# A change to a kernel

A Trainium2 kernel in raw Bass. Each change is traced through the code before it is run; then its result is given, and at the end why.

## The inputs

The reference program's inputs, by name, type and shape:

~~~text
x: float32 [4, 256, 64, 64]
L0_conv_wb: float32 [32, 512]
L0_conv_bb: float32 [32]
L0_conv_wc: float32 [32, 512]
L0_conv_bc: float32 [32]
L0_conv_wd: float32 [256, 512]
L0_conv_bd: float32 [256]
L0_conv_alpha: float32 []
L1_conv_w3: float32 [256, 1, 3, 3]
L1_conv_b3: float32 [256]
L1_conv_w5: float32 [256, 1, 5, 5]
L1_conv_b5: float32 [256]
L1_conv_w7: float32 [256, 1, 7, 7]
L1_conv_b7: float32 [256]
L1_conv_w_pw: float32 [256, 768]
L1_conv_b_pw: float32 [256]
L1_conv_w_a1: float32 [64, 256]
L1_conv_b_a1: float32 [64]
L1_conv_w_a2: float32 [3, 64]
L1_conv_b_a2: float32 [3]
~~~

## The kernel

This version passes the check below. Parts that the changes do not touch are left out, as marked.

~~~python
from contextlib import ExitStack
import numpy as np
import concourse.bass as bass
from concourse import mybir
F32, F16 = mybir.dt.float32, mybir.dt.float16
ALU = mybir.AluOpType
ACT = mybir.ActivationFunctionType
X, XY = mybir.AxisListType.X, mybir.AxisListType.XY
B, C, H, W = 4, 256, 64, 64
N = H * W
P = 128
CT = C // P
C8 = C // 8
KT = 2 * CT
GN_GROUP = 8
CHUNK = 512
NCH = N // CHUNK
KEYT = N // P
NB = CHUNK // P
ROWS = CHUNK // W
GC, WIN, TO = 8, 16, 10
TAPS = 7
NT = -(-H // TO)
NG = C // GC
SEG = 2 * TAPS
ULEN = SEG * 16 + 16
MO = TO * GC
GN_MAX = 182.0
XS = 16.0
WS = 2048.0
MAXROW = 32768.0
QK_TOP = 4096.0
P_TOP = 512.0
DV_SHIFT = 2.0 ** -8
DV_SCALE = XS * WS * DV_SHIFT
KW = 256.0
EPS = 1e-5
def build(nc, x, wall, w7, wpw, wa1, wa2, cols, rows, consts, out):
    ctx = ExitStack()
    with ctx:
        def sb(name, shape, dt=F32):
            return ctx.enter_context(nc.sbuf_tensor(name, shape, dt))
        def sem(name):
            return ctx.enter_context(nc.semaphore(name))
        x1w = nc.dram_tensor("x1w", [B, C, WIN, NT, W], F32)
        kern = nc.dram_tensor("kern", [C, ULEN], F16)
        scal_in = nc.dram_tensor("scal_in", [B, GC, NG, 2], F32)
        scal_out = nc.dram_tensor("scal_out", [B, GC, NG, 2], F32)
        cst_all = sb("cst_all", [P, 2 * P + NT + GC])
        ident, gmat = cst_all[:, 0:P], cst_all[:, P:2 * P]
        cst = cst_all[:, 2 * P:]
        identh = sb("identh", [P, P], F16)
        maskc = sb("maskc", [P, GC], F16)
        ones = sb("ones", [P, P])
        wh = sb("wh", [P, KT, C + 2 * C8], F16)
        wl = sb("wl", [P, KT, C + 2 * C8], F16)
        w7s = sb("w7s", [P, CT, 3, 49])
        wpws = sb("wpws", [P, 3 * CT, C])
        wa1s = sb("wa1s", [P, CT, 64])
        wa2s = sb("wa2s", [64, 3])
        col = sb("col", [P, 12])
        row = sb("row", [P, 64 + 3 + 1 + 49])
        BD, BPW, DWB, BBC, BA1 = 0, 2, 4, 10, 11
        bbrow, ba2r, alpha, cnt = row[:, 0:64], row[:, 64:67], row[:, 67:68], row[:, 68:117]
        small = sb("small", [P, 16])
        escale = sb("escale", [P, 1])
        lnp = sb("lnp", [P, 1])
        epst = sb("epst", [P, 1])
        qk_scale = sb("qk_scale", [64, 1])
        qk_bias = sb("qk_bias", [64, 1])
        vdesc = sb("vdesc", [P, CT])
        xin = sb("xin", [P, 2, CT, CHUNK])
        st0 = sb("st0", [P, B, NCH, CT, 6])
        me0 = sb("me0", [P, B * CT, 2])
        gn0 = sb("gn0", [P, 8, B * CT])
        gnp = sb("gnp", [P, B, CT, 4])
        hx = sb("hx", [P, CT, ROWS + 2, W])
        gcur = sb("gcur", [P, CT, 2])
        pairs = [sb(f"pairs_{o}", [P, CT, (ROWS + 1) * W]) for o in ("sum", "max")]
        threes = [sb(f"threes_{o}", [P, CT, ROWS, W + 2]) for o in ("sum", "max")]
        pooled = [sb(f"pooled_{o}", [P, CT, CHUNK]) for o in ("sum", "max")]
        cath = sb("cath", [P, KT, N], F16)
        catl = sb("catl", [P, KT, N], F16)
        vh = sb("vh", [P, KEYT, C + 2], F16)
        vl = sb("vl", [P, KEYT, C], F16)
        bq = sb("bq", [P, N], F16)
        ck = sb("ck", [P, N], F16)
        qk32 = sb("qk32", [64, CHUNK])
        pbuf = sb("pbuf", [P, 4, 2 * CHUNK])
        p32 = [pbuf[:, i, 0:CHUNK] for i in range(4)]
# ... lines 91 to 93 left out
        NW = C + 2 * C8
        wraw = flatp[:, 0:KT * NW].rearrange("p (k n) -> p k n", k=KT)
        wabs = flatp[:, KT * NW:2 * KT * NW].rearrange("p (k n) -> p k n", k=KT)
# ... lines 97 to 130 left out
        bank = [ctx.enter_context(nc.psum_tensor(f"bank{i}", [P, CHUNK], F32)) for i in range(8)]
# ... lines 132 to 135 left out
        s_part = sem("waits_parted")
        s_zero = sem("scratch_pads_zeroed")
        s_set = sem("setup_chain")
        s_setp = sem("setup_product_ready")
        s_seta = sem("setup_activation_ready")
        s_xin = [sem("stat_chunk_loaded_even"), sem("stat_chunk_loaded_odd")]
        s_xfree = sem("stat_chunk_free")
        s_poolset = sem("pool_setup")
        s_hx = [sem("halo_rows_loaded"), sem("halo_rows_loaded_odd")]
        s_high = sem("first_pools_high_ready")
        s_maxlow = sem("first_pools_max_low_ready")
        s_norm = sem("halo_rows_normalised")
        s_maxp = sem("pooled_maxima_ready")
        s_maxc = sem("pooled_maxima_chain")
        s_gcur = sem("pool_scalars_copied")
        s_pool = sem("pool_chain")
        s_cat = sem("pooled_rows_ready")
        s_qkps = sem("query_key_product_ready")
        s_qk32 = sem("query_key_scaled")
        s_qkh = sem("query_key_high_ready")
        s_qk = sem("query_key_low_ready")
        s_vps = sem("value_product_ready")
        s_vhi = sem("value_high_ready")
        s_vlo = sem("value_low_ready")
        s_mps = sem("max_scores_ready")
        s_mfree = sem("max_scores_reduced")
# ... lines 162 to 195 left out
        ts, ds = bass.ts, bass.ds
        def part(eng):
            eng.sem_inc(s_part, 1)
        def chain(eng, s, start, parted=False):
            def link(ins):
                link.count += 1
                ins.then_inc(s, 1)
                eng.wait_ge(s, start + link.count)
                if parted:
                    part(eng)
            link.count = 0
            return link
        N_SUM, N_MAX = 7, 3
# ... lines 209 to 214 left out
        U_LOADS_POOL = 6
        U_LOADS = WIN + 2 - U_LOADS_POOL
        Y_STORES = NT
        SP_STORES = 4
        POOL_STORES = Y_STORES - SP_STORES
        MAXSTEPS = NB * NCH
        xv = x.rearrange("b (t p) n -> b p t n", p=P)
        def first_image(eng, body):
            body(0, 0, 1, 0)
            with eng.Fori(0, NCH // 2 - 1) as h:
                body(h, 1, 0, 0)
                body(h + 1, 0, 0, 0)
            body(NCH // 2 - 1, 1, 0, 1)
        def stat_chunk(pair, odd, image):
            k = (B - 1) * odd + image - 1
            return k % 2, (B - 1) * pair + k // 2 + 1 + NCH // 2, 2 * (B - 1) * pair + k + 1 + NCH
        def beside(layer1, b, feature_chunk):
            chunks = iter(range(NCH))
            layer1(b, lambda: feature_chunk(b + 1, next(chunks)))
            for j in chunks:
                feature_chunk(b + 1, j)
        def nothing():
            pass
        def windows(link, eng, op, kind, first, last, hx=hx, between=nothing):
            n = ROWS + 2 - first - last
            two = pairs[kind][:, :, 0:(n - 1) * W].rearrange("p t (r w) -> p t r w", w=W)
            cols2 = pairs[kind][:, :, 0:ROWS * (W + 1)].rearrange("p t (r w) -> p t r w", w=W + 1)
            three = threes[kind]
            inner = three[:, :, :, 1:W + 1]
            link(eng.tensor_tensor(two, hx[:, :, 0:n - 1, :], hx[:, :, 1:n, :], op))
            between()
            if first:
                link(eng.tensor_copy(inner[:, :, 0, :], two[:, :, 0, :]))
            if last:
                link(eng.tensor_copy(inner[:, :, ROWS - 1, :], two[:, :, n - 2, :]))
            link(eng.tensor_tensor(inner[:, :, first:first + n - 2, :], two[:, :, 0:n - 2, :], hx[:, :, 2:n, :], op))
            between()
            link(eng.tensor_tensor(cols2, three[:, :, :, 0:W + 1], three[:, :, :, 1:W + 2], op))
            between()
            ins = eng.tensor_tensor(pooled[kind][:].rearrange("p t (r w) -> p t r w", w=W),
                                    cols2[:, :, :, 0:W], three[:, :, :, 2:W + 2], op)
            if kind == 0:
                link(ins)
            return ins
        def load_kernels(eng, some, s_loaded):
            for k in some:
                eng.dma_start(vker[k::WIN].rearrange("c g q j -> c g (q j)"),
                              bass.AP(kern, WIN - 1 - k, [[ULEN, GC], [GC * ULEN, NG], [1, SEG * 16]]))\
                    .then_inc(s_loaded, 16)
        def store_y(eng, b, gi, u, some, s_stored):
            eng.wait_ge(s_y, 2 + b * NG + gi + 1)
            for t in some:
                m = min(TO, H - TO * t)
                eng.dma_start(bass.AP(out.tensor, b * (C * N) + gi * (GC * N) + t * TO * W,
                                      [[W, m], [N, GC], [1, W]]),
                              yo[0:m * GC, u, t, :]).then_inc(s_stored[u], 16)
        @block.vector
        def _(dve):
            V = nc.vector
            link = chain(dve, s_set, 0)
            V.memset(lnp[:], float(np.log(P_TOP))).then_inc(s_pv, 4)
            V.memset(epst[:], EPS).then_inc(s_xfree, 2)
            V.memset(m2[:], 0.0).then_inc(s_vlo, 4)
            V.memset(mx[:], 0.0).then_inc(s_mfree, 2)
            V.memset(uker[:], 0.0).then_inc(s_cv, 2)
            V.memset(nmax[:], 0.0).then_inc(s_y, 2)
            link(V.memset(zeros, 0.0))
            hops["zeros"] = link.count
            link(V.memset(ones[:], 1.0))
            link(V.memset(threes[1][:], -3.0e38))
            link(V.memset(ck[96:98, :], MAXROW))
            link(V.memset(vh[:, :, C:C + 1], 1.0))
            def image_statistics(b0, b1):
                for b in range(b0, b1):
                    for t in range(CT):
                        link(V.bn_aggr(me0[:, b * CT + t, :], st0[:, b, :, t, :]))
                some = slice(b0 * CT, b1 * CT)
                link(V.tensor_tensor(gn0[:, 0, some], me0[:, some, 0], me0[:, some, 0], ALU.mult))
                link(V.tensor_tensor(me0[:, some, 1], me0[:, some, 1], gn0[:, 0, some], ALU.add))
                hops["me0", b0] = link.count
# ... lines 295 to 308 left out
                link(V.tensor_scalar(flat[:, :, 2], r0, small[:, 8:9], 1.0, ALU.mult, ALU.add))
                link(V.scalar_tensor_tensor(gn0[:, 6, some], mean0, small[:, 8:9], r0, ALU.mult, ALU.mult))
                for t in range(CT):
                    link(V.tensor_scalar(gnp[:, b0:b1, t, 3],
                                         gn0[:, 6, some].rearrange("p (b t) -> p t b", t=CT)[:, t, :],
                                         -1.0, small[:, 9 + t:10 + t], ALU.mult, ALU.add))
            with dve.Fori(0, NCH // 2) as h:
                for u in range(2):
                    dve.wait_ge(s_xin[u], 16 * (h + 1))
                    for t in range(CT):
                        ins = V.bn_stats(st0[:, 0, h * 2 + u, t, :], xin[:, u, t, :])
                    ins.then_inc(s_xfree, 1)
            dve.wait_ge(s_xfree, 2 + NCH)
            dve.wait_ge(s_load, 16 * 3)
            link(V.tensor_scalar(small[:, 8:9], alpha, -1.0, 1.0, ALU.mult, ALU.add))
            link(V.tensor_scalar(small[:, 9:11], col[:, BD:BD + CT], alpha, None, ALU.mult))
            image_statistics(0, 1)
            dve.wait_ge(s_setp, 1)
            image_scalars(0, 1, 1)
            def set_up_weights():
                dve.wait_ge(s_wload, 16)
                link(V.tensor_copy(identh[:], ident))
                link(V.tensor_copy(maskc[:], cst[:, NT:NT + GC]))
                link(V.scalar_tensor_tensor(wabs, wraw, -1.0, wraw, ALU.mult, ALU.max))
                hops["wabs"] = link.count
                dve.wait_ge(s_setp, 2)
                link(V.tensor_scalar(wtot, bank[0][:, 0:C + 2 * C8], 1e-30, None, ALU.max))
                hops["wtot"] = link.count
                for i in range(2):
                    span = wtot[:, C + i * C8:C + (i + 1) * C8]
                    link(V.tensor_reduce(small[:, i:i + 1], span, X, ALU.max))
                    link(V.tensor_scalar(span, span, 0.0, small[:, i:i + 1], ALU.mult, ALU.add))
                    link(V.tensor_reduce(small[:, 2 + i:3 + i], bbrow[:, i * C8:(i + 1) * C8], X, ALU.max,
                                         apply_absolute_value=True))
                    link(V.scalar_tensor_tensor(small[:, 4 + i:5 + i], small[:, i:i + 1], GN_MAX,
                                                small[:, 2 + i:3 + i], ALU.mult, ALU.add))
                    link(V.reciprocal(small[:, 6 + i:7 + i], small[:, 4 + i:5 + i]))
                    q = slice(i * C8, (i + 1) * C8)
                    link(V.scalar_tensor_tensor(qk_scale[q], small[q, i:i + 1], QK_TOP / (XS * WS),
                                                small[q, 6 + i:7 + i], ALU.mult, ALU.mult))
                    link(V.scalar_tensor_tensor(qk_bias[q], col[q, BBC:BBC + 1], QK_TOP,
                                                small[q, 6 + i:7 + i], ALU.mult, ALU.mult))
                link(V.scalar_tensor_tensor(escale[:], small[:, 4:5], QK_TOP ** -2, small[:, 5:6],
                                            ALU.mult, ALU.mult))
                link(V.reciprocal(wscale, wtot))
                for k in range(KT):
                    link(V.scalar_tensor_tensor(wabs[:, k, :], wraw[:, k, :], WS / 9.0 if k < CT else WS,
                                                wscale, ALU.mult, ALU.mult))
                link(V.tensor_copy(wh[:], wabs))
                link(V.tensor_tensor(wl[:], wabs, wh[:], ALU.subtract))
                hops["weights"] = link.count
                dve.wait_ge(s_setp, 3)
                link(V.tensor_scalar(vdesc[:], bank[1][:, 0:CT], alpha, 1.0 / DV_SCALE, ALU.mult, ALU.mult))
                hops["vdesc"] = link.count
            def pool_maxima(b, q, first, last, between):
                n = b * NCH + q
                dve.wait_ge(s_norm, CT * (n + 1))
                dve.wait_ge(s_cat, n)
                link = chain(dve, s_maxc, n * N_MAX + 2 * b + (0 if first else 1))
                windows(link, V, ALU.max, 1, first, last, between=between).then_inc(s_maxp, 1)
                assert link.count == N_MAX + first + last, link.count
            def feature_chunk(b, j):
                dve.wait_ge(s_qkh, b * NCH + j + 1)
                V.tensor_tensor(bq[32:64, ts(j, CHUNK)], qk32[0:32], bq[0:32, ts(j, CHUNK)], ALU.subtract)
                V.tensor_tensor(ck[64:96, ts(j, CHUNK)], qk32[32:64], ck[32:64, ts(j, CHUNK)],
                                ALU.subtract).then_inc(s_qk, 1)
                for u in range(4):
                    dve.wait_ge(s_vhi, b * KEYT + j * 4 + u + 1)
                    V.scalar_tensor_tensor(vl[:, j * 4 + u, :], bank[1 + u][:, 0:C], DV_SHIFT,
                                           vh[:, j * 4 + u, 0:C], ALU.mult, ALU.subtract)\
                        .then_inc(s_vlo, 1)
            def first_chunk(pair, odd, first, last):
                q = pair * 2 + odd
                dve.wait_ge(s_norm, CT * (q + 1))
                if not first:
                    dve.wait_ge(s_high, 2 * q)
                    dve.wait_ge(s_maxlow, q)
                windows(chain(dve, s_maxc, q * N_MAX + 1 - first), V, ALU.max, 1, first, last, hxs[odd])\
                    .then_inc(s_maxp, 1)
                def statistics(image):
                    u, loads, _ = stat_chunk(pair, odd, image)
                    dve.wait_ge(s_xin[u], 16 * loads)
                    for t in range(CT):
                        ins = V.bn_stats(st0[:, image, q, t, :], xin[:, u, t, :])
                    ins.then_inc(s_xfree, 1)
                statistics(1)
                dve.wait_ge(s_maxp, q + 1)
                dve.wait_ge(s_high, 2 * q + 1)
                V.tensor_tensor(catl[:, CT:KT, ts(q, CHUNK)], pooled[1][:], cath[:, CT:KT, ts(q, CHUNK)],
                                ALU.subtract).then_inc(s_maxlow, 1)
                if not first:
                    feature_chunk(0, q - 1)
                for image in range(2, B):
                    statistics(image)
                if first:
                    set_up_weights()
            def max_step(n, dst, e):
                dve.wait_ge(s_mps, n + 1)
                V.tensor_reduce(dst, aux[e][:], X, ALU.max).then_inc(s_mfree, 1)
            def max_pass(b):
                with dve.Fori(0, NB) as nb:
                    for c in range(NCH):
                        max_step(b * N // 16 + nb * NCH + c, mx[:, nb, c:c + 1], c % 2)
            def max_finish(r):
                dve.wait_ge(s_mfree, 2 + MAXSTEPS * (r + 1))
                dve.wait_ge(s_mrow, r)
                V.tensor_reduce(nmax[:], mx[:], X, ALU.max, negate=True).then_inc(s_mchain, 1)
                dve.wait_ge(s_mchain, 2 * r + 1)
                V.tensor_scalar(m2[:, :, 0], nmax[:], 1.0 / MAXROW, None, ALU.mult).then_inc(s_mchain, 1)
                dve.wait_ge(s_mchain, 2 * r + 2)
                V.scalar_tensor_tensor(m2[:, :, 1], nmax[:], 1.0 / MAXROW, m2[:, :, 0], ALU.mult, ALU.subtract)\
                    .then_inc(s_m2, 1)
            def low_part(s, i):
                dve.wait_ge(s_exp, s + 1)
                V.tensor_tensor(pl[i], p32[i], ph[i], ALU.subtract).then_inc(s_lo, 1)
            def finish(b, g, r, between=nothing):
                dve.wait_ge(s_xr, 16 * (r + 1))
                for t in range(CT):
# ... lines 427 to 454 left out
                def next_low():
                    s = next(step)
                    low_part(s0 + s, s % 4)
# ... lines 458 to 477 left out
            def attention(b, pool_next):
                max_finish(b * NCH)
                for u in range(2):
                    low_part(b * NCH * KEYT + u, u)
                group(b, 0, False, True, pool_next)
                with dve.Fori(1, NCH - 1) as g:
                    group(b, g, True, True, pool_next)
                group(b, NCH - 1, True, False, pool_next)
                finish(b, NCH - 1, b * NCH + NCH - 1)
            def layer1(b, between):
                link = chain(dve, s_l1, b * N_L1)
                T, S, M, A, SUB = V.tensor_tensor, V.scalar_tensor_tensor, ALU.mult, ALU.add, ALU.subtract
                def cols(a, n=1):
                    return l1[:, a:a + n]
# ... lines 492 to 536 left out
                def hid(a):
                    return l1[0:64, a:a + 1]
# ... lines 539 to 584 left out
            def convolution(b, with_max):
# ... lines 586 to 591 left out
                def prepare(gi, u, loads):
                    n = b * NG + gi
                    dve.wait_ge(s_xw[u], 16 * (b * (NG // 2) + loads))
                    dve.wait_ge(s_xgh, n)
                    dve.wait_ge(s_xgl, n)
                    V.scalar_tensor_tensor(xg[:], xw[:, u], sin[:, gi, 0:1],
                                           mrow[:, gi, :].unsqueeze(2).broadcast_to([P, NT, W]),
                                           ALU.subtract, ALU.mult).then_inc(s_xg, 1)
                    dve.wait_ge(s_cv, n + 1)
                    V.tensor_tensor(tmat[:, u], vker[:, gi, :, 0:TO].unsqueeze(3).broadcast_to([P, SEG, TO, GC]),
                                    maskc[:].unsqueeze(1).unsqueeze(1).broadcast_to([P, SEG, TO, GC]),
                                    ALU.mult).then_inc(s_tm, 1)
                    dve.wait_ge(s_xgh, n + 1)
                    V.tensor_tensor(xgl[:, u], xg[:], xgh[:, u], ALU.subtract).then_inc(s_xgl, 1)
                mxs = mx[:].rearrange("p n c -> p (n c)")
                def maxima(gi, u):
                    if with_max:
                        max_step((b + 1) * NCH * MAXSTEPS + gi, mxs[:, ds(gi, 1)], u)
# ... lines 610 to 612 left out
                    maxima(h * 2, 0)
                    prepare(h * 2 + 2, 0, h + 2)
                    maxima(h * 2 + 1, 1)
                prepare(NG - 1, 1, NG // 2)
                maxima(NG - 2, 0)
                maxima(NG - 1, 1)
            first_image(dve, first_chunk)
            feature_chunk(0, NCH - 1)
            dve.wait_ge(s_xfree, 2 + B * NCH)
            image_statistics(1, B)
            max_pass(0)
            dve.wait_ge(s_setp, 4)
            image_scalars(1, B, 2)
            dve.wait_ge(s_lload, 16 * 4)
            with dve.Fori(0, B - 1) as b:
# ... lines 628 to 634 left out
        def _(act):
            A = nc.scalar.activation
            def feature_chunk(b, j):
                cs = ts(j, CHUNK)
                act.wait_ge(s_qkps, b * NCH + j + 1)
                act.wait_ge(s_qk, b * NCH + j)
                A(qk32[:], bank[0][0:64, :], ACT.Identity, bias=qk_bias[:], scale=qk_scale[:]).then_inc(s_qk32, 1)
                act.wait_ge(s_qk32, b * NCH + j + 1)
                A(bq[0:32, cs], qk32[0:32], ACT.Copy)
                A(bq[64:96, cs], qk32[0:32], ACT.Copy)
                A(ck[0:32, cs], qk32[32:64], ACT.Copy)
                A(ck[32:64, cs], qk32[32:64], ACT.Copy).then_inc(s_qkh, 1)
                for u in range(4):
                    act.wait_ge(s_vps, b * KEYT + j * 4 + u + 1)
                    A(vh[:, j * 4 + u, 0:C], bank[1 + u][:, 0:C], ACT.Copy, scale=DV_SHIFT).then_inc(s_vhi, 1)
            def normalise(pair, odd, first, last):
                act.wait_ge(s_hx[odd], 16 * CT * (pair + 1))
                for t in range(CT):
                    rowsx = hxs[odd][:, t, 0:ROWS + 2 - first - last, :]
                    A(rowsx, rowsx, ACT.Identity, bias=gnp[:, 0, t, 1:2], scale=gnp[:, 0, t, 0:1]).then_inc(s_norm, 1)
            def first_chunk(pair, odd, first, last):
                q = pair * 2 + odd
                if first:
                    normalise(0, 0, 1, 0)
                if not last:
                    normalise(pair + odd, 1 - odd, 0, 0)
                act.wait_ge(s_maxp, q + 1)
                A(cath[:, CT:KT, ts(q, CHUNK)], pooled[1][:], ACT.Copy).then_inc(s_high, 1)
                if not first:
                    feature_chunk(0, q - 1)
                act.wait_ge(s_pool, N_SUM0 * (q + 1) + 1 + last)
                A(cath[:, 0:CT, ts(q, CHUNK)], pooled[0][:], ACT.Copy).then_inc(s_high, 1)
            def exp_step(s, i):
                act.wait_ge(s_st, s + 1)
                act.wait_ge(s_pv, s + 1)
                A(ph[i], sT[i % 2][:], ACT.Exp, bias=lnp[:], scale=escale[:])
                A(p32[i], sT[i % 2][:], ACT.Exp, bias=lnp[:], scale=escale[:]).then_inc(s_exp, 1)
            def store_rows(r, g):
                act.wait_ge(s_mrow, r + 1)
                A(bq[96:98, ts(g, CHUNK)], aux[0][96:98, :], ACT.Copy).then_inc(s_rows, 1)
# ... lines 675 to 691 left out
            def attention(b):
                store_rows(b * NCH, 0)
                for u in range(2):
                    exp_step(b * NCH * KEYT + u, u)
                with act.Fori(0, NCH - 1) as g:
                    group(b, g, True)
                group(b, NCH - 1, False)
            def layer1(b, between):
                c0 = b * N_L1
                between()
                between()
                act.wait_ge(s_l1, c0 + hops["var"])
                A(l1[:, 12:14], l1[:, 10:12], ACT.Sqrt, bias=epst[:]).then_inc(s_l1a, 1)
                between()
                between()
                act.wait_ge(s_l1, c0 + hops["hid"])
                A(l1[0:64, 34:35], l1[0:64, 33:34], ACT.Exp).then_inc(s_l1a, 1)
                between()
                act.wait_ge(s_l1, c0 + hops["logits"])
                A(l1[:, 44:47], l1[:, 40:43], ACT.Exp, bias=l1[:, 43:44]).then_inc(s_l1a, 1)
                between()
                act.wait_ge(s_l1, c0 + hops["wk"])
                uk = uker[:, :, 0:SEG * 16].rearrange("p t (q j) -> p t q j", j=16)[:, :, :, 9:16]
                for t in range(CT):
                    ins = A(uk[:, t, 0:TAPS], wk[:, t, :].rearrange("p (d e) -> p d e", e=7), ACT.Copy)
                ins.then_inc(s_l1a, 1)
            def high_part(b, gi, u):
                n = b * NG + gi
                act.wait_ge(s_xg, n + 1)
                act.wait_ge(s_cv, n + 1)
                A(xgh[:, u], xg[:], ACT.Copy).then_inc(s_xgh, 1)
            def evacuate(b, gi, h, u):
                n = b * NG + gi
                act.wait_ge(s_cv, 2 + n + 1)
                act.wait_ge(s_out[u], 16 * SP_STORES * (b * (NG // 2) + h))
                act.wait_ge(s_outp[u], 16 * POOL_STORES * (b * (NG // 2) + h))
                A(yo[:, u], acc[u][0:MO, 0:NT * W].rearrange("p (t w) -> p t w", w=W), ACT.Identity,
                  bias=sout[:, gi, 1:2], scale=sout[:, gi, 0:1]).then_inc(s_y, 1)
            def convolution(b):
                act.wait_ge(s_uld, 16 * U_LOADS * (b + 1))
                for u in range(2):
                    high_part(b, u, u)
                with act.Fori(0, NG // 2 - 1) as h:
                    for u in range(2):
                        evacuate(b, h * 2 + u, h, u)
                        high_part(b, h * 2 + u + 2, u)
                for u in range(2):
                    evacuate(b, NG - 2 + u, NG // 2 - 1, u)
            def deviations(b0, b1):
                act.wait_ge(s_set, hops["var0", b0])
                some = slice(b0 * CT, b1 * CT)
                A(gn0[:, 4, some], gn0[:, 3, some], ACT.Sqrt, bias=epst[:]).then_inc(s_seta, 1)
# ... lines 744 to 757 left out
        def _(pe):
            MM = nc.tensor.matmul
            NW = C + 2 * C8
            def product3(out_ap, stat, mov, start, stop):
                terms = [(s, m) for sh, sl, mh, ml in zip(*stat, *mov) for s, m in ((sh, mh), (sh, ml), (sl, mh))]
                for i, (s, m) in enumerate(terms):
                    ins = MM(out_ap, s, m, start=start and i == 0, stop=stop and i == len(terms) - 1)
                return ins
            def feature_chunk(b, j, first=False):
                after_attention = not first and j == 0
                if after_attention:
                    pe.wait_ge(s_on, NB * NCH * b)
                cs = ts(j, CHUNK)
                pe.wait_ge(s_cat, b * NCH + j + 1)
                if first:
                    pe.wait_ge(s_maxlow, j + 1)
                pe.wait_ge(s_qk32, b * NCH + j)
                ks = range(KT)
                product3(bank[0][0:64, :], ([wh[:, k, C:NW] for k in ks], [wl[:, k, C:NW] for k in ks]),
                         ([cath[:, k, cs] for k in ks], [catl[:, k, cs] for k in ks]), True, True)\
                    .then_inc(s_qkps, 1)
                for u in range(4):
                    if after_attention and u == 3:
                        pe.wait_ge(s_exp, NCH * KEYT * b)
                    pe.wait_ge(s_vlo, b * KEYT + j * 4 + u + 1)
                    tc = ts(j * 4 + u, P)
                    product3(bank[1 + u][:, 0:C], ([cath[:, k, tc] for k in ks], [catl[:, k, tc] for k in ks]),
                             ([wh[:, k, 0:C] for k in ks], [wl[:, k, 0:C] for k in ks]), True, True)\
                        .then_inc(s_vps, 1)
            def max_block(n, q, k, e):
                pe.wait_ge(s_mfree, n + 1)
                MM(aux[e][:], bq[0:96, q], ck[0:96, k], start=True, stop=True).then_inc(s_mps, 1)
            def max_pass(b):
                with pe.Fori(0, NB) as nb:
                    for c in range(NCH):
                        max_block(b * NCH * MAXSTEPS + nb * NCH + c, ts(nb, P), ts(c, CHUNK), c % 2)
            def turn_maxima(r):
                pe.wait_ge(s_m2, r + 1)
                for nb in range(NB):
                    ins = MM(aux[0][96:98, nb * P:(nb + 1) * P], m2[:, nb, :], identh[:], start=True, stop=True)
                ins.then_inc(s_mrow, 1)
            def scores(g, t, i):
                MM(sT[i % 2][:], ck[0:98, ts(t, P)], bq[0:98, ts(g, CHUNK)], start=True, stop=True).then_inc(s_st, 1)
            def group(b, g, with_finish, with_next, first_group):
                r = b * NCH + g
# ... lines 803 to 848 left out
            def turn_sums(r, groups):
                pe.wait_ge(s_on, NB * (r + 1))
                pe.wait_ge(s_mfree, 2 + MAXSTEPS * groups)
                for t in range(CT):
                    for nb in range(NB):
                        ins = nc.tensor.transpose(aux[t][:, nb * P:(nb + 1) * P], onorm[:, nb, t * P:(t + 1) * P],
                                                  ident)
                    ins.then_inc(s_turn, 1)
            def attention(b):
                pe.wait_ge(s_mfree, 2 + MAXSTEPS * (b * NCH + 1))
                turn_maxima(b * NCH)
                pe.wait_ge(s_vlo, 4 + KEYT * (b + 1))
                pe.wait_ge(s_y, 2 + NG * b)
                pe.wait_ge(s_rows, b * NCH + 1)
                for u in range(2):
                    scores(0, u, u)
                group(b, 0, False, True, True)
                with pe.Fori(1, NCH - 1) as g:
                    group(b, g, True, True, False)
                group(b, NCH - 1, True, False, False)
                turn_sums(b * NCH + NCH - 1, b * NCH + NCH)
            def layer1(b, between):
                c0 = b * N_L1
                between()
                between()
                pe.wait_ge(s_exp, NCH * KEYT * (b + 1))
                pe.wait_ge(s_l1, c0 + hops["me"])
                MM(tiny[:, 0:4], gmat, l1[:, 0:4], start=True, stop=True).then_inc(s_l1p, 1)
                between()
                pe.wait_ge(s_l1, c0 + hops["mean_k"])
                for o in range(CT):
                    for i in range(3 * CT):
                        k, t = i // CT, i % CT
                        ins = MM(tiny[:, 8 + o:9 + o], wpws[:, i, o * P:(o + 1) * P],
                                 l1[:, 24 + t * 3 + k:25 + t * 3 + k], start=(i == 0), stop=(i == 3 * CT - 1))
                ins.then_inc(s_l1p, 1)
                between()
                pe.wait_ge(s_l1, c0 + hops["g"])
                for o in range(CT):
                    ins = MM(tiny[0:64, 16:17], wa1s[:, o, :], l1[:, 30 + o:31 + o], start=(o == 0), stop=(o == CT - 1))
                ins.then_inc(s_l1p, 1)
                between()
                pe.wait_ge(s_l1, c0 + hops["hbc"])
                MM(tiny[:, 24:27], hbc[:], wa2s[:], start=True, stop=True).then_inc(s_l1p, 1)
# ... lines 893 to 919 left out
            def group_means(b0, b1):
                pe.wait_ge(s_set, hops["me0", b0])
                MM(tiny[:, 2 * b0 * CT:2 * b1 * CT], gmat, me0[:, b0 * CT:b1 * CT].rearrange("p i v -> p (i v)"),
                   start=True, stop=True).then_inc(s_setp, 1)
            group_means(0, 1)
            pe.wait_ge(s_set, hops["wabs"])
            for k in range(KT):
                ins = MM(bank[0][:, 0:NW], ones[:], wabs[:, k, :], start=(k == 0), stop=(k == KT - 1))
            ins.then_inc(s_setp, 1)
            pe.wait_ge(s_set, hops["wtot"])
            for t in range(CT):
                ins = MM(bank[1][:, t:t + 1], wtot[0:1, t * P:(t + 1) * P], ones[0:1, 0:1], start=True, stop=True)
            ins.then_inc(s_setp, 1)
            pe.wait_ge(s_set, hops["vdesc"])
            with pe.Fori(0, NCH) as j:
                feature_chunk(0, j, True)
            group_means(1, B)
            pe.wait_ge(s_qk, NCH)
            max_pass(0)
            with pe.Fori(0, B - 1) as b:
                attention(b)
# ... lines 941 to 946 left out
        def _(pool):
            G = nc.gpsimd
            def pools(b, q, first, last):
                n = b * NCH + q
                nrow = ROWS + 2 - first - last
                pool.wait_ge(s_hx[0], 16 * CT * (n + 1 - NCH // 2))
                part(pool)
                for t in range(CT):
                    rowsx = hx[:, t, 0:nrow, :]
                    G.tensor_scalar(rowsx, rowsx, gcur[:, t, 0:1], gcur[:, t, 1:2], ALU.mult, ALU.add)\
                        .then_inc(s_norm, 1)
                pool.wait_ge(s_norm, CT * (n + 1))
                part(pool)
                link = chain(pool, s_pool, NCH * N_SUM0 + (n - NCH) * N_SUM + 2 * b + (0 if first else 1),
                             parted=True)
                windows(link, G, ALU.add, 0, first, last)
                def split(kind):
                    dst_h, dst_l = (c[:, kind * CT:(kind + 1) * CT, ts(q, CHUNK)] for c in (cath, catl))
                    link(G.tensor_copy(dst_h, pooled[kind][:]))
                    return G.tensor_tensor(dst_l, pooled[kind][:], dst_h, ALU.subtract)
                link(split(0))
                pool.wait_ge(s_maxp, n + 1)
                part(pool)
                split(1).then_inc(s_cat, 1)
                pool.wait_ge(s_cat, n + 1)
                part(pool)
                assert link.count == N_SUM + first + last, link.count
            def image(b):
                G.tensor_copy(gcur[:], gnp[:, b, :, 0:2]).then_inc(s_gcur, 1)
                pool.wait_ge(s_gcur, b)
                part(pool)
                pools(b, 0, 1, 0)
                with pool.Fori(1, NCH - 1) as q:
                    pools(b, q, 0, 0)
                pools(b, NCH - 1, 0, 1)
            G.memset(threes[0][:], 0.0).then_inc(s_poolset, 1)
            pool.wait_ge(s_poolset, 1)
            def first_chunk(pair, odd, first, last):
                q = pair * 2 + odd
                pool.wait_ge(s_norm, CT * (q + 1))
                part(pool)
                windows(chain(pool, s_pool, q * N_SUM0 + 1 - first, parted=True), G, ALU.add, 0, first, last,
                        hxs[odd])
                pool.wait_ge(s_high, 2 * q + 2)
                part(pool)
                G.tensor_tensor(catl[:, 0:CT, ts(q, CHUNK)], pooled[0][:], cath[:, 0:CT, ts(q, CHUNK)],
                                ALU.subtract).then_inc(s_cat, 1)
                pool.wait_ge(s_cat, q + 1)
                part(pool)
            first_image(pool, first_chunk)
            pool.wait_ge(s_set, hops["gnp", 1])
            def stores_of(b):
                pool.wait_ge(s_usto, 16 * 5 * (b + 1))
                part(pool)
                load_kernels(pool, range(WIN - U_LOADS_POOL, WIN), s_uldp)
                with pool.Fori(0, NG // 2) as h:
                    for u in range(2):
                        store_y(pool, b, h * 2 + u, u, range(SP_STORES, Y_STORES), s_outp)
            with pool.Fori(1, B) as b:
                pool.wait_ge(s_vps, b * KEYT)
                part(pool)
                image(b)
                stores_of(b - 1)
            stores_of(B - 1)
        @block.sync
        def _(sp):
            with sp.Fori(0, NCH // 2) as h:
                for u in range(2):
                    sp.wait_ge(s_xfree, h * 2 + u + 1)
                    sp.dma_start(xin[:, u], xv[0, :, :, ts(h * 2 + u, CHUNK)]).then_inc(s_xin[u], 16)
            sp.dma_start(cst_all[:], consts).then_inc(s_load, 16)
            for dst, src in ((col[:], cols), (row[:], rows)):
                sp.dma_start(dst, src).then_inc(s_load, 16)
            def halo_rows(b, q, hx, s_loaded):
                r0 = max(0, ROWS * q - 1) if isinstance(q, int) else ROWS * q - 1
                n = ROWS + 1 if isinstance(q, int) and q in (0, NCH - 1) else ROWS + 2
                for t in range(CT):
                    sp.dma_start(hx[:, t, 0:n, :].rearrange("p r w -> p (r w)"),
                                 xv[b, :, t, ds(r0 * W, n * W)]).then_inc(s_loaded, 16)
            halo_rows(0, 0, hxs[0], s_hx[0])
            halo_rows(0, 1, hxs[1], s_hx[1])
            sp.dma_start(wraw, wall).then_inc(s_wload, 16)
            def first_chunk(pair, odd):
                q = pair * 2 + odd
                for image in range(1, B):
                    u, _, chunks = stat_chunk(pair, odd, image)
                    sp.wait_ge(s_xfree, chunks)
                    sp.dma_start(xin[:, u], xv[image, :, :, ts(q, CHUNK)]).then_inc(s_xin[u], 16)
                sp.wait_ge(s_cat, q + 1)
                sp.wait_ge(s_maxp, q + 1)
                if isinstance(q, int) and q + 2 >= NCH:
                    return
                halo_rows(0, q + 2, hxs[odd], s_hx[odd])
# ... lines 1040 to 1053 left out
            def halo_load(b, q):
                sp.wait_ge(s_cat, b * NCH + q)
                halo_rows(b, q, hx, s_hx[0])
            def store_x1(b, g):
                sp.wait_ge(s_x1, (b * NCH + g + 1) * CT)
                for t, a, z in pieces[g]:
                    k = a + 3 - TO * t
                    for ct in range(CT):
                        sp.dma_start(bass.AP(x1w, b * (NT * C * WIN * W) + (ct * P * WIN * NT + k * NT + t) * W,
                                             [[WIN * NT * W, P], [NT * W, z - a], [1, W]]),
                                     x1c[:, ct, (a - ROWS * g) * W:(z - ROWS * g) * W]).then_inc(s_x1o, 16)
                sp.wait_ge(s_x1o, 16 * (stores[NCH] * b + stores[g + 1]))
                part(sp)
            def attention(b, pool_next):
                for g in range(NCH):
                    if pool_next:
                        halo_load(b + 1, g)
                    if g:
                        store_x1(b, g - 1)
                    sp.dma_start(xin[:, 0], xv[b, :, :, ts(g, CHUNK)]).then_inc(s_xr, 16)
                store_x1(b, NCH - 1)
            def window_load(b, gi, u):
                sp.dma_start(xw[:, u], bass.AP(x1w, b * (NT * C * WIN * W) + gi * (GC * WIN * NT * W),
                                               [[NT * W, P], [W, NT], [1, W]])).then_inc(s_xw[u], 16)
            def layer1(b):
                for u in range(2):
                    window_load(b, u, u)
                sp.wait_ge(s_l1, N_L1 * b + hops["svec"])
                part(sp)
                sp.wait_ge(s_uld, 16 * U_LOADS * b)
                part(sp)
                sp.wait_ge(s_uldp, 16 * U_LOADS_POOL * b)
                part(sp)
                for dst, v in ((scal_in, 0), (scal_out, 2)):
                    for t in range(CT):
                        sp.dma_start(bass.AP(dst, b * (GC * NG * 2) + t * (NG // CT) * 2,
                                             [[2, NG // CT], [NG * 2, GC], [1, 2]]),
                                     svec[:, t, v:v + 2]).then_inc(s_usto, 16)
                sp.wait_ge(s_l1, N_L1 * (b + 1))
                part(sp)
                sp.dma_start(bass.AP(kern, 0, [[ULEN, P], [P * ULEN, CT], [1, ULEN]]), uker[:])\
                    .then_inc(s_usto, 16)
                sp.wait_ge(s_usto, 16 * 5 * (b + 1))
                load_kernels(sp, range(WIN - U_LOADS_POOL), s_uld)
                sp.dma_start(sin[:].rearrange("p g v -> p (g v)"),
                             bass.AP(scal_in, b * (GC * NG * 2), [[NG * 2, GC], [0, WIN], [1, NG * 2]]))\
                    .then_inc(s_uld, 16)
                sp.dma_start(sout[:].rearrange("p g v -> p (g v)"),
                             bass.AP(scal_out, b * (GC * NG * 2), [[0, TO], [NG * 2, GC], [1, NG * 2]]))\
                    .then_inc(s_uld, 16)
            def convolution(b):
                def next_load(gi, u):
                    sp.wait_ge(s_xg, b * NG + gi + 1)
                    window_load(b, gi + 2, u)
                next_load(0, 0)
                with sp.Fori(0, NG // 2 - 2) as h:
                    for u in range(2):
                        next_load(h * 2 + u + 1, 1 - u)
                        store_y(sp, b, h * 2 + u, u, range(SP_STORES), s_out)
                next_load(NG - 3, 1)
                for gi in range(NG - 4, NG):
                    store_y(sp, b, gi, gi % 2, range(SP_STORES), s_out)
            sp.wait_ge(s_zero, 16 * 4 * B)
            sp.wait_ge(s_xfree, 2 + B * NCH)
            with sp.Fori(0, B - 1) as b:
                attention(b, True)
                layer1(b)
                convolution(b)
            attention(B - 1, False)
            layer1(B - 1)
# ... lines 1124 to 1127 left out
def kernel(**inputs):
# ... lines 1129 to 1131 left out
    def tiles(w):
        return np.ascontiguousarray(w.reshape(-1, P, w.shape[-1]).transpose(1, 0, 2))
    def vec(v):
        v = v.reshape(-1)
        if v.size < P:
            return np.pad(v, (0, P - v.size)).reshape(P, 1)
        return np.ascontiguousarray(v.reshape(-1, P).T)
    def kernel7(w):
        e = (TAPS - w.shape[-1]) // 2
        w = np.pad(w[:, 0], ((0, 0), (e, e), (e, e)))
        return np.ascontiguousarray(w.transpose(0, 2, 1)[:, :, ::-1]).reshape(C, 49)
# ... lines 1143 to 1168 left out
    aps = [nc.dram_tensor(k, v.shape, mybir.dt.from_np(v.dtype), kind="ExternalInput").ap()
           for k, v in arrays.items()]
    out = nc.dram_tensor("out", [B, C, N], F32, kind="ExternalOutput").ap()
# ... lines 1172 to 1175 left out
~~~

## The check

Each version is built for the chip and then run in the instruction-level simulator with its race detector on. The run must end, and the outputs must be finite and agree with the reference within bounds. A version can fail by a data race, a semaphore race, a deadlock, NaN or inf, wrong values, a read of memory that it has not written, or a refusal by the build. The simulator fills memory that was never written with NaN and refuses most reads of bytes that still belong to an earlier tile.

## Change 1, to the kernel above

~~~diff
--- before.py
+++ after.py
@@ -52,8 +52,9 @@
         identh = sb("identh", [P, P], F16)
         maskc = sb("maskc", [P, GC], F16)
         ones = sb("ones", [P, P])
-        wh = sb("wh", [P, KT, C + 2 * C8], F16)
-        wl = sb("wl", [P, KT, C + 2 * C8], F16)
+        wh = sb("wh", [P, KT, C], F16)
+        wl = sb("wl", [P, KT, C], F16)
+        wqk = sb("wqk", [P, KT, 4 * C8], F16)
         w7s = sb("w7s", [P, CT, 3, 49])
         wpws = sb("wpws", [P, 3 * CT, C])
         wa1s = sb("wa1s", [P, CT, 64])
@@ -66,7 +67,7 @@
         escale = sb("escale", [P, 1])
         lnp = sb("lnp", [P, 1])
         epst = sb("epst", [P, 1])
-        qk_scale = sb("qk_scale", [64, 1])
+        qk_scale = sb("qk_scale", [P, 1])
         qk_bias = sb("qk_bias", [64, 1])
         vdesc = sb("vdesc", [P, CT])
         xin = sb("xin", [P, 2, CT, CHUNK])
@@ -81,6 +82,7 @@
         pooled = [sb(f"pooled_{o}", [P, CT, CHUNK]) for o in ("sum", "max")]
         cath = sb("cath", [P, KT, N], F16)
         catl = sb("catl", [P, KT, N], F16)
+        x0 = cath[:].rearrange("p k n -> p (k n)").bitcast(F32).rearrange("p (h t n) -> p h t n", h=NCH // 2, t=CT)
         vh = sb("vh", [P, KEYT, C + 2], F16)
         vl = sb("vl", [P, KEYT, C], F16)
         bq = sb("bq", [P, N], F16)
@@ -139,6 +141,7 @@
         s_setp = sem("setup_product_ready")
         s_seta = sem("setup_activation_ready")
         s_xin = [sem("stat_chunk_loaded_even"), sem("stat_chunk_loaded_odd")]
+        s_x0 = [sem(f"first_image_quarter_{h}_loaded") for h in range(NCH // 2)]
         s_xfree = sem("stat_chunk_free")
         s_poolset = sem("pool_setup")
         s_hx = [sem("halo_rows_loaded"), sem("halo_rows_loaded_odd")]
@@ -152,6 +155,7 @@
         s_cat = sem("pooled_rows_ready")
         s_qkps = sem("query_key_product_ready")
         s_qk32 = sem("query_key_scaled")
+        s_qkadd = sem("query_key_complete")
         s_qkh = sem("query_key_high_ready")
         s_qk = sem("query_key_low_ready")
         s_vps = sem("value_product_ready")
@@ -227,7 +231,7 @@
             body(NCH // 2 - 1, 1, 0, 1)
         def stat_chunk(pair, odd, image):
             k = (B - 1) * odd + image - 1
-            return k % 2, (B - 1) * pair + k // 2 + 1 + NCH // 2, 2 * (B - 1) * pair + k + 1 + NCH
+            return k % 2, (B - 1) * pair + k // 2 + 1, 2 * (B - 1) * pair + k + 1
         def beside(layer1, b, feature_chunk):
             chunks = iter(range(NCH))
             layer1(b, lambda: feature_chunk(b + 1, next(chunks)))
@@ -281,9 +285,6 @@
             link(V.memset(zeros, 0.0))
             hops["zeros"] = link.count
             link(V.memset(ones[:], 1.0))
-            link(V.memset(threes[1][:], -3.0e38))
-            link(V.memset(ck[96:98, :], MAXROW))
-            link(V.memset(vh[:, :, C:C + 1], 1.0))
             def image_statistics(b0, b1):
                 for b in range(b0, b1):
                     for t in range(CT):
@@ -312,13 +313,12 @@
                     link(V.tensor_scalar(gnp[:, b0:b1, t, 3],
                                          gn0[:, 6, some].rearrange("p (b t) -> p t b", t=CT)[:, t, :],
                                          -1.0, small[:, 9 + t:10 + t], ALU.mult, ALU.add))
-            with dve.Fori(0, NCH // 2) as h:
+            for h in range(NCH // 2):
+                dve.wait_ge(s_x0[h], 16)
                 for u in range(2):
-                    dve.wait_ge(s_xin[u], 16 * (h + 1))
                     for t in range(CT):
-                        ins = V.bn_stats(st0[:, 0, h * 2 + u, t, :], xin[:, u, t, :])
-                    ins.then_inc(s_xfree, 1)
-            dve.wait_ge(s_xfree, 2 + NCH)
+                        ins = V.bn_stats(st0[:, 0, h * 2 + u, t, :], x0[:, h, t, u * CHUNK:(u + 1) * CHUNK])
+                link(ins)
             dve.wait_ge(s_load, 16 * 3)
             link(V.tensor_scalar(small[:, 8:9], alpha, -1.0, 1.0, ALU.mult, ALU.add))
             link(V.tensor_scalar(small[:, 9:11], col[:, BD:BD + CT], alpha, None, ALU.mult))
@@ -344,8 +344,9 @@
                                                 small[:, 2 + i:3 + i], ALU.mult, ALU.add))
                     link(V.reciprocal(small[:, 6 + i:7 + i], small[:, 4 + i:5 + i]))
                     q = slice(i * C8, (i + 1) * C8)
-                    link(V.scalar_tensor_tensor(qk_scale[q], small[q, i:i + 1], QK_TOP / (XS * WS),
-                                                small[q, 6 + i:7 + i], ALU.mult, ALU.mult))
+                    for half in (q, slice(2 * C8 + i * C8, 2 * C8 + (i + 1) * C8)):
+                        link(V.scalar_tensor_tensor(qk_scale[half], small[half, i:i + 1], QK_TOP / (XS * WS),
+                                                    small[half, 6 + i:7 + i], ALU.mult, ALU.mult))
                     link(V.scalar_tensor_tensor(qk_bias[q], col[q, BBC:BBC + 1], QK_TOP,
                                                 small[q, 6 + i:7 + i], ALU.mult, ALU.mult))
                 link(V.scalar_tensor_tensor(escale[:], small[:, 4:5], QK_TOP ** -2, small[:, 5:6],
@@ -354,8 +355,10 @@
                 for k in range(KT):
                     link(V.scalar_tensor_tensor(wabs[:, k, :], wraw[:, k, :], WS / 9.0 if k < CT else WS,
                                                 wscale, ALU.mult, ALU.mult))
-                link(V.tensor_copy(wh[:], wabs))
-                link(V.tensor_tensor(wl[:], wabs, wh[:], ALU.subtract))
+                for high, low, span in ((wh[:], wl[:], wabs[:, :, 0:C]),
+                                        (wqk[:, :, 0:2 * C8], wqk[:, :, 2 * C8:], wabs[:, :, C:])):
+                    link(V.tensor_copy(high, span))
+                    link(V.tensor_tensor(low, span, high, ALU.subtract))
                 hops["weights"] = link.count
                 dve.wait_ge(s_setp, 3)
                 link(V.tensor_scalar(vdesc[:], bank[1][:, 0:CT], alpha, 1.0 / DV_SCALE, ALU.mult, ALU.mult))
@@ -367,7 +370,11 @@
                 link = chain(dve, s_maxc, n * N_MAX + 2 * b + (0 if first else 1))
                 windows(link, V, ALU.max, 1, first, last, between=between).then_inc(s_maxp, 1)
                 assert link.count == N_MAX + first + last, link.count
-            def feature_chunk(b, j):
+            def feature_chunk(b, j, between=nothing):
+                dve.wait_ge(s_qk32, b * NCH + j + 1)
+                V.scalar_tensor_tensor(qk32[:], bank[0][64:128, :], qk_scale[64:128, :], qk32[:],
+                                       ALU.mult, ALU.add).then_inc(s_qkadd, 1)
+                between()
                 dve.wait_ge(s_qkh, b * NCH + j + 1)
                 V.tensor_tensor(bq[32:64, ts(j, CHUNK)], qk32[0:32], bq[0:32, ts(j, CHUNK)], ALU.subtract)
                 V.tensor_tensor(ck[64:96, ts(j, CHUNK)], qk32[32:64], ck[32:64, ts(j, CHUNK)],
@@ -396,10 +403,11 @@
                 dve.wait_ge(s_high, 2 * q + 1)
                 V.tensor_tensor(catl[:, CT:KT, ts(q, CHUNK)], pooled[1][:], cath[:, CT:KT, ts(q, CHUNK)],
                                 ALU.subtract).then_inc(s_maxlow, 1)
-                if not first:
-                    feature_chunk(0, q - 1)
-                for image in range(2, B):
-                    statistics(image)
+                if first:
+                    statistics(2)
+                else:
+                    feature_chunk(0, q - 1, lambda: statistics(2))
+                statistics(3)
                 if first:
                     set_up_weights()
             def max_step(n, dst, e):
@@ -616,9 +624,10 @@
                 prepare(NG - 1, 1, NG // 2)
                 maxima(NG - 2, 0)
                 maxima(NG - 1, 1)
+            dve.wait_ge(s_poolset, 4)
             first_image(dve, first_chunk)
             feature_chunk(0, NCH - 1)
-            dve.wait_ge(s_xfree, 2 + B * NCH)
+            dve.wait_ge(s_xfree, 2 + (B - 1) * NCH)
             image_statistics(1, B)
             max_pass(0)
             dve.wait_ge(s_setp, 4)
@@ -638,8 +647,8 @@
                 cs = ts(j, CHUNK)
                 act.wait_ge(s_qkps, b * NCH + j + 1)
                 act.wait_ge(s_qk, b * NCH + j)
-                A(qk32[:], bank[0][0:64, :], ACT.Identity, bias=qk_bias[:], scale=qk_scale[:]).then_inc(s_qk32, 1)
-                act.wait_ge(s_qk32, b * NCH + j + 1)
+                A(qk32[:], bank[0][0:64, :], ACT.Identity, bias=qk_bias[:], scale=qk_scale[0:64, :]).then_inc(s_qk32, 1)
+                act.wait_ge(s_qkadd, b * NCH + j + 1)
                 A(bq[0:32, cs], qk32[0:32], ACT.Copy)
                 A(bq[64:96, cs], qk32[0:32], ACT.Copy)
                 A(ck[0:32, cs], qk32[32:64], ACT.Copy)
@@ -771,11 +780,15 @@
                 pe.wait_ge(s_cat, b * NCH + j + 1)
                 if first:
                     pe.wait_ge(s_maxlow, j + 1)
-                pe.wait_ge(s_qk32, b * NCH + j)
+                pe.wait_ge(s_qkadd, b * NCH + j)
                 ks = range(KT)
-                product3(bank[0][0:64, :], ([wh[:, k, C:NW] for k in ks], [wl[:, k, C:NW] for k in ks]),
-                         ([cath[:, k, cs] for k in ks], [catl[:, k, cs] for k in ks]), True, True)\
-                    .then_inc(s_qkps, 1)
+                for k in ks:
+                    both = (bank[0][:], wqk[:, k, :], cath[:, k, cs])
+                    high = (bank[0][0:64, :], wqk[:, k, 0:64], catl[:, k, cs])
+                    for out_ap, stat, mov in ((high, both) if k == KT - 1 else (both, high)):
+                        ins = MM(out_ap, stat, mov, start=(k == 0 and stat is both[1]),
+                                 stop=(k == KT - 1 and stat is both[1]))
+                ins.then_inc(s_qkps, 1)
                 for u in range(4):
                     if after_attention and u == 3:
                         pe.wait_ge(s_exp, NCH * KEYT * b)
@@ -931,6 +944,7 @@
                 ins = MM(bank[1][:, t:t + 1], wtot[0:1, t * P:(t + 1) * P], ones[0:1, 0:1], start=True, stop=True)
             ins.then_inc(s_setp, 1)
             pe.wait_ge(s_set, hops["vdesc"])
+            pe.wait_ge(s_poolset, 4)
             with pe.Fori(0, NCH) as j:
                 feature_chunk(0, j, True)
             group_means(1, B)
@@ -980,7 +994,10 @@
                     pools(b, q, 0, 0)
                 pools(b, NCH - 1, 0, 1)
             G.memset(threes[0][:], 0.0).then_inc(s_poolset, 1)
-            pool.wait_ge(s_poolset, 1)
+            G.memset(threes[1][:], -3.0e38).then_inc(s_poolset, 1)
+            G.memset(ck[96:98, :], MAXROW).then_inc(s_poolset, 1)
+            G.memset(vh[:, :, C:C + 1], 1.0).then_inc(s_poolset, 1)
+            pool.wait_ge(s_poolset, 4)
             def first_chunk(pair, odd, first, last):
                 q = pair * 2 + odd
                 pool.wait_ge(s_norm, CT * (q + 1))
@@ -1010,10 +1027,8 @@
             stores_of(B - 1)
         @block.sync
         def _(sp):
-            with sp.Fori(0, NCH // 2) as h:
-                for u in range(2):
-                    sp.wait_ge(s_xfree, h * 2 + u + 1)
-                    sp.dma_start(xin[:, u], xv[0, :, :, ts(h * 2 + u, CHUNK)]).then_inc(s_xin[u], 16)
+            for h in range(NCH // 2):
+                sp.dma_start(x0[:, h], xv[0, :, :, ts(h, 2 * CHUNK)]).then_inc(s_x0[h], 16)
             sp.dma_start(cst_all[:], consts).then_inc(s_load, 16)
             for dst, src in ((col[:], cols), (row[:], rows)):
                 sp.dma_start(dst, src).then_inc(s_load, 16)
@@ -1114,7 +1129,7 @@
                 for gi in range(NG - 4, NG):
                     store_y(sp, b, gi, gi % 2, range(SP_STORES), s_out)
             sp.wait_ge(s_zero, 16 * 4 * B)
-            sp.wait_ge(s_xfree, 2 + B * NCH)
+            sp.wait_ge(s_xfree, 2 + (B - 1) * NCH)
             with sp.Fori(0, B - 1) as b:
                 attention(b, True)
                 layer1(b)
~~~

### Trace

1. Hunks in order.
- `wh`, `wl` shrink to C columns; new `wqk` [P, 4, 128] F16.
- `qk_scale` grows to [P, 1].
- `x0`: F32 view of `cath`, shape (h=4, t=2, n).
- New semaphores `s_x0[0..3]` and `s_qkadd`.
- `stat_chunk` drops the offsets NCH//2 and NCH.
- Three memsets leave the DVE.
- Image-0 `bn_stats` read `x0`, wait on `s_x0[h]`, chain on `s_set`.
- `qk_scale` is written in four 32-partition slices.
- High and low weights split into `wh`/`wl` and `wqk`.
- DVE `feature_chunk` gains a `scalar_tensor_tensor` from `bank[0][64:128]` into `qk32`, raising `s_qkadd`.
- `statistics(2)` moves into `between`.
- DVE waits on `s_poolset` 4; `s_xfree` target becomes 2+(B-1)*NCH.
- ACT waits on `s_qkadd`, uses `qk_scale[0:64]`.
- PE waits on `s_qkadd`; new matmul pattern into `bank[0]`; waits on `s_poolset` 4.
- Pool does the three memsets.
- SP loads `x0` in four DMAs; new `s_xfree` target.

2. The shape of `x0`. `cath` holds 4×4096 F16, so 8192 F32 per partition; h=4, t=2 gives n=1024, equal to `2 * CHUNK`. The source `xv[0, :, :, ts(h, 1024)]` is [128, 2, 1024]. `x0[:, h, t, u*512:(u+1)*512]` is chunk 2h+u of tile t, stored to `st0[:, 0, h*2+u, t]`. The indices agree.

3. Can ACT overwrite `cath` while `bn_stats` still reads `x0`? The first write is `A(cath[:, CT:KT, ...])` after `s_maxp` 1. DVE raises `s_maxp` in `windows`, after each `link(ins)` has waited on `s_set`. The increment sits only on the last of four `bn_stats` per h, as the old `ins.then_inc(s_xfree, 1)` covered two; the Trainium skill ("PSUM — Partial Sum Buffer") calls the VectorE queue strict FIFO. The `cath[:, 0:CT]` write follows later on ACT. The DMA writes are ordered before both through `s_x0[h]` 16, one semaphore per DMA. All 8 chunks of all 4 k-rows are rewritten before PE reads them under `s_cat`/`s_maxlow`, so no stale `x0` bytes reach a matmul.

4. `s_xfree` and `s_xin`. The memset gives `s_xfree` = 2. For pair 0, odd 0: k=0,1,2; chunks = 1,2,3; loads = 1,1,2; u = 0,1,0. SP's third load into `xin[:, 0]` waits for 3 = 2 + one statistic, which is the read of slot 0. Odd 1: k=3,4,5; u=1,0,1; loads 2,3,3; chunks 4,5,6. Last, pair 3 odd 1, k=5: loads 9+2+1=12, chunks 18+5+1=24; twelve loads per slot in all. The total is 2+24=26 = `2 + (B - 1) * NCH`. DVE still takes images in order 1, 2, 3 per chunk, so the counts hold. SP lines 1040 to 1053 are left out.

5. Moved memsets. `threes[1]` is first touched by DVE `windows`, after `dve.wait_ge(s_poolset, 4)`. `ck[96:98]` and `vh[:, :, C]` are read by PE after `pe.wait_ge(s_poolset, 4)`. All waiters now wait for 4, the total. ACT writes `vh[:, .., 0:C]` and `ck[0:64]`, disjoint bytes, and after PE's wait in any case. The removed `link` calls only shift `hops`, which is read from `link.count`. `ck[96:98]` starts at partition 96, a quadrant start. No gap here.

6. Weights. `wabs[:, :, C:]` has 64 columns; `wqk[:, :, 0:64]` gets the high part and `wqk[:, :, 64:128]` the low part, each linked. `small[64:96, 0]`, `small[96:128, 1]` and columns 6, 7 are written on all 128 partitions, since `wtot` comes from `bank[0][:, ...]` of a `ones` matmul and `bbrow` from `row` [P, ...]. So `qk_scale[64:96]` is the query scale and `[96:128]` the key scale, matching the `wqk` low columns. Inputs of that instruction all start at the same partition.

7. PE accumulation into `bank[0]`. k=0: `both` with start=True writes 128 partitions, clearing then setting the bits on four quadrants; `high` adds on 0:64. k=1, 2 likewise without start. k=3: `high`, then `both` with stop. The test `stat is both[1]` compares the same object within one k. Partitions 0:64 get wh·cath + wh·catl, partitions 64:128 get wl·cath: the three terms of `product3`. `s_qkps` rides on the last matmul. Whether the builder accepts a 64-partition matmul inside a 128-partition group, the Trainium skill does not say; by the written-bit rule the sums are right.

8. `bank[0]` ordering. PE chunk j waits `s_qkadd >= j`, raised by the DVE read of chunk j-1, which waits `s_qk32`, raised by ACT's read. So PE write, ACT read of 0:64 and DVE read of 64:128 are serial. ACT's write of `qk32` for j waits `s_qk >= j`, raised after DVE's subtractions of j-1. ACT's own copies of j-1 precede those through `s_qkh`. ACT copies wait `s_qkadd >= j+1`. `bank[0]` may also alias `aux`, `sT` or `tiny` (lines 132 to 135 are left out). After image 0, `pe.wait_ge(s_qk, NCH)` precedes `max_pass`, and `pe.wait_ge(s_vlo, 4 + KEYT * (b + 1))` precedes `scores`; DVE raises both after its `bank[0]` read. `group_means(1, B)` writes `tiny` before `s_qk`; its bank is not printed.

9. Deadlock? DVE `first_chunk(q)` waits `s_qk32 >= q` after raising `s_maxlow` to q+1. ACT reaches `feature_chunk(0, q-1)` after `s_maxp` q+1 and needs `s_qkps >= q` and `s_qk >= q-1`. PE chunk q-1 needs `s_cat >= q`, `s_maxlow >= q`, `s_qkadd >= q-1`, all raised earlier. ACT then waits `s_qkadd >= q`, raised before `between()`. `statistics(2)` needs an SP load gated by `s_xfree`, already counted, and by `s_cat`/`s_maxp` of chunk q-1. In `layer1`, PE makes two `between()` calls first; chunk 1 needs `s_qkadd` from DVE's first `between`, and PE already needed `s_vlo` from the same DVE call. DVE `layer1` is left out, but the new waits follow the order of the old `s_qkh` and `s_vlo` waits within each call. No new cycle appears.

10. Legality of the new DVE instruction: `scalar_tensor_tensor(qk32[:], bank[0][64:128, :], qk_scale[64:128, :], qk32[:])`. One tensor input is PSUM, which is allowed. The SBUF tensor input `qk32` starts at partition 0; the pointer scalar `qk_scale[64:128]` is in SBUF and starts at partition 64. The Trainium skill ("VectorE: DVE Perf Modes") states that the compiler back end compares the start partitions of the SBUF inputs of `scalar_tensor_tensor`, counting the pointer scalar, and refuses the instruction with NCC_IBIR297 when they differ; the exemption is only for a pointer scalar in PSUM. Here 64 differs from 0. In the existing instructions the SBUF inputs agree: `qk32[0:32]` with `bq[0:32]`, `qk32[32:64]` with `ck[32:64]`; only outputs shift. This instruction is the first with differing SBUF input starts.

11. Weighing. Counts, aliasing and accumulation close. The mismatch in step 10 holds on every schedule and is met at build, before any simulation. The unprinted bank of `tiny` is only a possible race, later. The forecast is a refusal by the build.

Verdict before the run: the build refuses it (chance of passing: 12 in 100).

### Result

The version failed with a data race.

~~~text
RaceCondition: Serialization hazard (Pool instruction with Q7 core 6 writing SBUF partitions 96-111 then Pool instruction with Q7 core 0 writing SBUF partitions 96-111): the earlier instruction is Pool instruction #6 and engine Pool is only synchronized with Pool instructions through #4 when the current instruction issues; two Q7 cores both reading, or both writing, the same 16 SBUF partitions at the same time can corrupt data and hang the Pool engine (seen on trn2 hardware). Make the Pool engine wait for the earlier instruction's completion before it issues the current one.
Earlier instruction:
I-8475 :  PL Memset out=[dt.float32@threes_max_set:[[1056, 128], [1, 1056]]] mode=Const constant=4284592614  update:S[pool_setup]++1
Current instruction:
I-8476 :  PL Memset out=[dt.float16@ck_set+393216:[[4096, 2], [1, 4096]]] mode=Const constant=30720  update:S[pool_setup]++1
~~~

## Trying a fix

The change moved three memsets to Pool and issues them back to back. The message's earlier instruction #6 is `G.memset(threes[1][:], -3.0e38)`: 128 partitions, so Q7 core 6 writes 96-111. The current one is `G.memset(ck[96:98, :], MAXROW)`: its cores are counted from partition 96, so core 0 writes there. Pool is synchronised only through #4, because the first wait, `pool.wait_ge(s_poolset, 4)`, stands after all four memsets. The same slip follows: `G.memset(vh[:, :, C:C + 1], 1.0)` starts at partition 0, so its core 6 meets core 0 of the `ck` memset. With this order kept on Pool, a repair has to supply a completion wait or an explicit drain on both sides of the `ck` memset. Counts 2 and 3 of `s_poolset` do so. Reordering cannot, unless `ck` comes last or first, and even then one wait or explicit drain is owed.

~~~diff
--- before.py
+++ after.py
@@ -996,5 +996,7 @@
             G.memset(threes[0][:], 0.0).then_inc(s_poolset, 1)
             G.memset(threes[1][:], -3.0e38).then_inc(s_poolset, 1)
+            pool.wait_ge(s_poolset, 2)
             G.memset(ck[96:98, :], MAXROW).then_inc(s_poolset, 1)
+            pool.wait_ge(s_poolset, 3)
             G.memset(vh[:, :, C:C + 1], 1.0).then_inc(s_poolset, 1)
             pool.wait_ge(s_poolset, 4)
~~~

Count 2 needs both `threes` memsets and count 3 needs the `ck` memset, so neither change of core starts early. The total stays 4, and only Pool raises `s_poolset`, so no deadlock arises and the uncounted increments follow each wait. The `qk_scale[64:128, :]` instruction of step 10 seems to have passed the build, since the message names a race. Hidden faults may remain in the new `bank[0]` read or in memory shared through left-out lines. Chance of passing: 77 in 100.

The patched version passed the check.

The run confirms that the waits on counts 2 and 3 of `s_poolset` remove the reported race and leave no other that the check finds; the patched version was not run on a chip. This cures the fault: each pair whose core mapping differs is now ordered, and the two `threes` memsets stay free to overlap. It gives up only the overlap around the `ck` memset and keeps the whole change. The wait before the `vh` memset was not tested alone.

## Why change 1 failed

The deciding rule comes from the message: two Q7 cores must not both write, or both read, the same 16 SBUF partitions at once, even in different tensors. The Trainium skill ("GPSIMD Engine Reference") says consecutive Pool instructions are no barrier between cores. Before the change the moved memsets ran on the DVE under `link`, and Pool's single memset had its own wait. The message reports corruption and hangs on trn2.

The trace in hindsight. Step 5 went wrong: "`ck[96:98]` starts at partition 96, a quadrant start. No gap here." It checked the consumers of `s_poolset` on DVE and PE, but not the order of the four Pool memsets among themselves. It treated the removed `link` calls as shifting only `hops`, though they were also the waits between these writes. Pool code nearby waits after its compute instructions, through `chain(pool, ...)` or a `pool.wait_ge`; only the two `G.tensor_scalar` calls of `pools`, which cover the same 128 partitions, share one wait.

Steps 10 and 11 forecast a refusal by the build, at 12 in 100 for passing, over the `scalar_tensor_tensor` with `qk_scale[64:128, :]` and `qk32[:]`. The build accepted it, and the patched version keeps that instruction and passes. The result thus disagrees with the forecast drawn from the cited skill rule. Nothing printed says why, or whether this build applies that rule; the instruction's behaviour on a chip is not run. The counts in steps 2 and 4 recount correctly.

To carry over. When writes move from a linked DVE chain to GpSimd, look for Pool instructions with no completion wait between them, adjacent or not, in which different Q7 cores both write, or both read, the same 16 partitions. The cores are counted from the operand's start partition, so compare the start partitions first, even when the tensors differ. Writes with the same start partition, such as the two `threes` memsets, need no wait for this hazard.
